# A change to a kernel

A Trainium2 kernel in raw Bass for eight cores. Each change is traced through the code before it is run; then its result is given, and at the end why.

## The inputs

The reference program's inputs, by name, type and shape, before any split over the cores:

~~~text
L0_attn_x: float32 [8, 2048, 1024]
L0_attn_Wq: float32 [1024, 1024]
L0_attn_Wk: float32 [1024, 1024]
L0_attn_Wv: float32 [2048, 1024]
L0_attn_Wg: float32 [2048, 1024]
L0_attn_Wgk1: float32 [32, 1024]
L0_attn_Wgk2: float32 [1024, 32]
L0_attn_bgk2: float32 [1024]
L0_attn_Wout: float32 [1024, 2048]
L0_attn_rms_w: float32 [512]
L0_ffn_router_w: float32 [8, 1024]
L0_ffn_w1: float32 [1024, 16384]
L0_ffn_w2: float32 [16384, 1024]
L0_c: float32 [8, 1024]
L0_wmod: float32 [1024, 6144]
~~~

## The kernel

This version passes the check below. Parts that the changes do not touch are left out, as marked.

~~~python
import contextlib
import numpy as np
import ml_dtypes
import concourse.bass as bass
import concourse.mybir as mybir
from concourse.bass_utils import run_bass_kernel_spmd
F32 = mybir.dt.float32
BF16 = mybir.dt.bfloat16
I32 = mybir.dt.int32
U32 = mybir.dt.uint32
AF = mybir.ActivationFunctionType
ALU = mybir.AluOpType
AX = mybir.AxisListType
N = 2048
D = 1024
# ... lines 16 to 18 left out
NCH = 16
# ... lines 20 to 22 left out
ROW = D + 8
NSLOT = 39
NQA = 20
BIG = 1 << 22
# ... lines 27 to 32 stand in the diff
        take_a = s < NLEAD or (s - NLEAD) % 2 == 1
        if take_a and a == NQA:
# ... lines 35 to 44 left out
SEQ = slot_order()
QUEUE = [q for q, n in SEQ]
TURN = [n for q, n in SEQ]
# ... lines 48 to 54 stand in the diff
    wqk_d = dram("WqkT", [8, 128, 2048], F32)
    wv_d = dram("WvT", [8, 128, 2048], F32)
# ... lines 57 to 61 left out
    w1_d = dram("w1t", [8192, 2048], F32)
    w2_d = dram("w2t", [8192, 2048], F32)
    c_d = dram("cT", [128, 8], F32)
    wmod_d = dram("wmod", [D, 6 * D], F32)
# ... lines 66 to 68 left out
    y_d = dram("y", [N + NDUMP, D], F32, kind="ExternalOutput")
    w1b_d = nc.dram_tensor("w1b", [6144, 2048], BF16).ap()
    w2b_d = nc.dram_tensor("w2b", [6144, 2048], BF16).ap()
    rows_d = nc.dram_tensor("xrows", [NE * CAP, ROW // 2], I32).ap()
    w1g_d = w1b_d.rearrange("(r c) n -> r (c n)", c=2)
    w2g_d = w2b_d.rearrange("(r c) n -> r (c n)", c=2)
# ... lines 75 to 81 stand in the diff
                off = place[0]
                place[0] = off + (size + 31) // 32 * 32
            return nc.alloc_sbuf_tensor_at(nm, [128, cols], dt, offset=off)[:, :], off
# ... lines 85 to 87 left out
        wo, o_wo = at("wo", 16384, BF16)
# ... lines 89 to 105 stand in the diff
        kd = [kd0, kd1]
        qeT, o_qeT = at("qeT", 1024, BF16)
        kdT, _ = at("kdT", 1024, BF16)
        v, _ = at("v", 2048, BF16)
# ... lines 110 to 116 stand in the diff
        junk, _ = at("junk", 512, BF16)
        consb, _ = at("consb", 768, BF16)
        consf, _ = at("consf", 448, F32)
# ... lines 120 to 126 stand in the diff
        mods, _ = at("mods", 32, F32)
        ebl, _ = at("ebl", 8 * NCH, F32)
        sm, _ = at("sm", 160, F32)
        mxi, _ = at("mxi", 8, U32)
        posi, _ = at("posi", 8, I32)
        maskb, _ = at("maskb", 8, BF16)
        run, _ = at("run", 8, F32)
        sbuf_end = place[0]
        assert sbuf_end <= 229344, sbuf_end
        st1, mv1, rs1 = sm[:, 0:12], sm[:, 12:14], sm[:, 14:15]
        st2, mv2, rs2 = sm[:, 16:28], sm[:, 28:30], sm[:, 30:31]
# ... lines 138 to 146 left out
        w2q = [wv, wo]
# ... lines 148 to 154 stand in the diff
        ta, _ = at("ta", 320, F32, o_Sb)
        tb_, _ = at("tb", 320, F32, o_Sb + 1280)
# ... lines 157 to 163 left out
        es, sst, rem, ofs = tab("es", 40), tab("sst", 40), tab("rem", 40), tab("ofs", 40)
        chg, wof, gix = tab("chg", 40), tab("wof", 40), tab("gix", 40)
        val, pad = tab("val", 40), tab("pad", 40)
        gidx, widx = tab("gidx", 40, I32), tab("widx", 160, I32)
        gate, geq, sidx = tab("gate", 4), tab("geq", 4), tab("sidx", 4, I32)
        val0, gidx0 = tab("val0", 1), tab("gidx0", 1, I32)
# ... lines 170 to 176 stand in the diff
        eps, mln16, one = consf[:, 0:1], consf[:, 1:2], consf[:, 2:3]
# ... lines 178 to 183 left out
        R = [ps("R%d" % i, [128, 512], F32)[:, :] for i in range(3)]
        SA = ps("SA", [128, 512], F32)[:, :]
        SB = ps("SB", [128, 512], F32)[:, :]
        OB = [ps("O%d" % i, [128, 512], F32)[:, :] for i in range(2)]
        T = ps("T", [128, 1024], BF16)[:, :]
        Th2 = [OB[0].bitcast(BF16), OB[1].bitcast(BF16)]
        Y2 = [SA, SB]
# ... lines 191 to 199 stand in the diff
        d_m3 = sem("d_m3")
# ... lines 201 to 203 left out
        d_wg = [sem("d_wg%d" % k) for k in range(8)]
# ... lines 205 to 211 stand in the diff
        d_w1f = [[sem("d_w1f%d%d" % (q, j)) for j in range(4)] for q in range(2)]
# ... lines 213 to 216 left out
        t_m3 = sem("t_m3")
# ... lines 218 to 235 left out
        t_Th = sem("t_Th")
# ... lines 237 to 239 left out
        t_The = sem("t_The")
# ... lines 241 to 248 stand in the diff
        v_st1 = sem("v_st1")
        v_xn = sem("v_xn")
# ... lines 251 to 261 left out
        v_st2 = sem("v_st2")
        v_xn2 = sem("v_xn2")
# ... lines 264 to 279 left out
        a_gl = sem("a_gl")
# ... lines 281 to 287 left out
        a_Sb = sem("a_Sb")
# ... lines 289 to 292 left out
        p_x1 = sem("p_x1")
        p_z = sem("p_z")
        def has(c):
            return 0 <= c < NCH
        def out_of(i):
            return i - 1 if i > 1 else -1
        with nc.Block() as block:
            @block.sync
            def _(sp):
                sp.dma_start(out=consb, in_=consb_d).then_inc(d_c, 16)
# ... lines 303 to 331 stand in the diff
                for k in range(8):
                    g.dma_start(out=mst1[k], in_=wmod_d[k * 128:(k + 1) * 128, 0:2048]).then_inc(d_m1[k], 16)
# ... lines 334 to 354 left out
                def first_w1(q, js=range(4)):
                    for j in js:
                        r0 = 7168 * q + j * 256
                        g.dma_start(out=w1q[q][:, j * 4096:(j + 1) * 4096].rearrange("p (c n) -> p c n", c=2),
                                    in_=w1_d[r0:r0 + 256, :].rearrange("(p c) n -> p c n", c=2)).then_inc(d_w1f[q][j], 16)
                def first_w2(q, js=range(4)):
                    for j in js:
# ... lines 362 to 376 stand in the diff
                                    op=ALU.add).then_inc(p_x1, 1)
                def scatter_rows(c):
                    g.wait_ge(v_idx, c + 1)
                    for t in range(2):
# ... lines 381 to 394 stand in the diff
                        g.wait_ge(t_v, 64)
# ... lines 396 to 409 stand in the diff
                scatter_rows(14)
# ... lines 411 to 416 stand in the diff
                        out=rowg[s % 4].bitcast(I32), out_offset=None, in_=rows_d,
                        in_offset=bass.IndirectOffsetOnAxis(gidx[:, c:c + 1] if s > 0 else gidx0, 0),
                        bounds_check=rows_end, oob_is_err=False).then_inc(d_row[s % 4], 16)
                def gather_w1(s, j):
                    c = 4 * ORDER[s] + j
                    g.indirect_dma_start(
# ... lines 423 to 449 stand in the diff
                        if s > 0:
# ... lines 451 to 453 left out
                    if s + 1 < NSLOT and NEXT[s + 1] is not None:
                        for j in range(4):
                            g.wait_ge(t_w1, 4 * (s + 1) + j + 1)
# ... lines 457 to 463 stand in the diff
                    if s < 2:
# ... lines 465 to 468 left out
                    g.indirect_dma_start(
                        out=y_d, out_offset=bass.IndirectOffsetOnAxis(sidx[:, s % 4:s % 4 + 1], 0),
                        in_=yb[s % 4], in_offset=None,
                        compute_op=ALU.add).then_inc(d_sa[s % 2], 16)
# ... lines 473 to 475 left out
            def _(pe):
# ... lines 477 to 479 left out
                for k in range(8):
                    pe.wait_ge(d_m1[k], 16)
                    for cc in range(16):
                        mm = pe.matmul(OB[1][:, cc:cc + 1], mst1[k][:, cc * 128:(cc + 1) * 128],
                                       siluc[:, k:k + 1], start=False, stop=(k == 7 and cc == 15))
                    mm.then_inc(t_m1, 1)
                def mod2_piece(k):
# ... lines 487 to 489 left out
                    for cc in range(24):
                        mm = pe.matmul(OB[1][:, 16 + cc:17 + cc], mst2[k % 5][:, cc * 128:(cc + 1) * 128],
                                       siluc[:, k:k + 1], start=False, stop=(k == 7 and cc == 23))
                    mm.then_inc(t_m2, 1)
                def gate_row(hf):
                    if hf > 0:
# ... lines 496 to 501 stand in the diff
                    if G < 2:
# ... lines 503 to 509 left out
                    if G > 0:
                        pe.wait_ge(a_Sb, 8 * (G - 1) + 2 * h + 2)
# ... lines 512 to 519 left out
                    if G < NCH - 1:
                        for j in range(2):
# ... lines 522 to 524 left out
                            mm = pe.matmul(SA if j == 0 else SB, kd[G % 2][:, kb * 128:(kb + 1) * 128],
                                           v[:, h * 512:(h + 1) * 512], start=True, stop=True)
                        mm.then_inc(t_st, 1)
                def transposes(dst, src, n, k0=0):
                    for k in range(n):
                        mm = pe.transpose(dst[:, k * 128:(k + 1) * 128],
                                          src[:, (k0 + k) * 128:(k0 + k + 1) * 128], identb)
                    return mm
                def scores():
                    for h in range(NH):
                        for j in range(2):
                            kb = 2 * h + j
                            mm = pe.matmul(R[2][:, h * 128:(h + 1) * 128], kdT[:, kb * 128:(kb + 1) * 128],
                                           qeT[:, kb * 128:(kb + 1) * 128], start=(j == 0), stop=(j == 1))
                    mm.then_inc(t_A, 1)
                def route(bank):
                    pe.wait_ge(d_rt, 16)
                    for k in range(8):
                        mm = pe.matmul(bank[:, 0:8], h2T[:, k * 128:(k + 1) * 128],
# ... lines 544 to 563 left out
                for i in range(-2, 15):
# ... lines 565 to 660 left out
                    if has(P):
# ... lines 662 to 672 left out
                        transposes(T, qe, 8).then_inc(t_Tqe, 1)
# ... lines 674 to 676 left out
                        transposes(T, kd[P % 2], 8).then_inc(t_Tkd, 1)
# ... lines 678 to 680 left out
                        mod2_piece(5)
# ... lines 682 to 688 stand in the diff
                            pe.wait_ge(d_wg[k], 16)
                            for h in range(NH):
                                mm = pe.matmul(GB0[h], hT[:, k * 128:(k + 1) * 128],
                                               wg[:, k * 2048 + h * 512:k * 2048 + h * 512 + 512],
                                               start=(k == 0), stop=(k == 7))
                                if k == 7:
                                    mm.then_inc(t_g, 1)
# ... lines 696 to 718 left out
                    if has(G):
                        pe.wait_ge(v_og, 4 * G + 4)
                        pe.wait_ge(v_ogT, 2 * G + 1)
                        transposes(T, sg, 8, 8).then_inc(t_Tog, 1)
# ... lines 723 to 729 left out
                    if has(L):
                        pe.wait_ge(v_xn, L + 1)
# ... lines 732 to 735 left out
                        transposes(T, xn, 8).then_inc(t_Tx, 1)
# ... lines 737 to 742 stand in the diff
                scores()
# ... lines 744 to 755 left out
                transposes(T, sg, 8).then_inc(t_Tog, 1)
                pe.wait_ge(v_og, 64)
                pe.wait_ge(v_ogT, 31)
                transposes(T, sg, 8, 8).then_inc(t_Tog, 1)
# ... lines 760 to 762 left out
                pe.wait_ge(v_U, 8 * (NCH - 1))
                out_half(1, SB)
                pe.wait_ge(v_xn2, 15)
                transposes(T, rowl[0], 8).then_inc(t_Th, 1)
# ... lines 767 to 771 left out
                pe.wait_ge(v_xn2, 16)
                transposes(T, rowl[1], 8).then_inc(t_Th, 1)
                pe.wait_ge(v_h2T, 16)
                pe.wait_ge(v_m, 31)
# ... lines 776 to 788 stand in the diff
                        pe.wait_ge(v_hT2, s)
                    transposes(T, rowg[s % 4], 8).then_inc(t_T2, 1)
                def first_product(s, j):
                    q = QUEUE[s]
                    if TURN[s] == 0:
                        pe.wait_ge(d_w1f[q][j], 16)
                    else:
                        pe.wait_ge(d_w1[q][j], 16 * TURN[s])
                    if 4 * s + j >= 3:
                        pe.wait_ge(a_he, 4 * s + j - 2)
                    for k in range(8):
                        w0 = j * 4096 + k * 512
                        mm = pe.matmul(R[(4 * s + j) % 3], hT2[s % 2][:, k * 128:(k + 1) * 128],
                                       w1q[q][:, w0:w0 + 512], start=(k == 0), stop=(k == 7))
                    mm.then_inc(t_w1, 1)
# ... lines 804 to 808 left out
                def second_product(s):
# ... lines 810 to 814 left out
                    for f in range(16):
# ... lines 816 to 822 left out
                        for hf in range(2):
                            w0 = f * 1024 + hf * 512
                            mm = pe.matmul(Y2[hf], heT[:, f * 128:(f + 1) * 128],
# ... lines 826 to 854 left out
            def _(act):
                seq = [0]
                def chained(inst):
                    inst.then_inc(a_self, 1)
                    seq[0] += 1
                    act.wait_ge(a_self, seq[0])
# ... lines 861 to 883 left out
                def state_copies(G, hs):
                    for h in hs:
                        act.wait_ge(t_o, 4 * G + h + 1)
                        for j in range(2):
                            kb = 2 * h + j
                            act.wait_ge(v_U, 8 * G + kb + 1)
                            act.activation(out=Sb[:, kb * 512:(kb + 1) * 512],
                                           in_=U[:, kb * 512:(kb + 1) * 512], func=AF.Copy,
                                           scale=ebl[:, G * 8 + kb:G * 8 + kb + 1]).then_inc(a_Sb, 1)
                def rstd2(c):
                    act.wait_ge(v_st2, c + 1)
                    chained(act.activation(out=lnv2, in_=mv2[:, 1:2], func=AF.Ln, bias=eps))
                    act.activation(out=rs2, in_=lnv2, func=AF.Exp, scale=-0.5).then_inc(a_r2, 1)
                def gate_exp(c):
                    act.wait_ge(v_d, c + 1)
                    act.activation(out=ee, in_=dd, func=AF.Exp).then_inc(a_gx, 1)
                for i in range(-2, 15):
                    L, P, G, O, Rr = i + 2, i + 1, i, out_of(i), i - 2
                    act.preload_act_table_set("natural_log_exp_and_others")
# ... lines 903 to 915 stand in the diff
                            squares(G, [0])
                        else:
                            square(G, 0)
                    if has(P):
                        for hf in range(2):
# ... lines 921 to 927 left out
                            act.activation(out=kd[P % 2][:, hf * 512:(hf + 1) * 512], in_=R[hf],
                                           func=AF.Exp).then_inc(a_em, 1)
# ... lines 930 to 990 left out
            def _(ve):
                seq = [0]
                def chained(inst):
                    inst.then_inc(v_self, 1)
                    seq[0] += 1
                    ve.wait_ge(v_self, seq[0])
                def col(c0, k):
                    return modc[:, c0 + k:c0 + k + 1]
                def clamp(out, src):
                    chained(ve.tensor_copy(out=mods[:, 0:8], in_=src))
                    chained(ve.tensor_single_scalar(out=mods[:, 8:16], in_=mods[:, 0:8], scalar=0.0,
                                                    op=ALU.is_ge))
                    chained(ve.tensor_scalar(out=mods[:, 8:16], in0=mods[:, 8:16], scalar1=2.0,
                                             scalar2=-1.0, op0=ALU.mult, op1=ALU.add))
                    chained(ve.tensor_tensor(out=mods[:, 16:24], in0=mods[:, 0:8], in1=mods[:, 8:16],
                                             op=ALU.mult))
                    chained(ve.tensor_single_scalar(out=mods[:, 16:24], in_=mods[:, 16:24], scalar=0.25,
                                                    op=ALU.max))
                    chained(ve.tensor_tensor(out=out, in0=mods[:, 16:24], in1=mods[:, 8:16],
                                             op=ALU.mult))
                def spread(c0, hf):
                    for k in range(4):
                        mm = ve.tensor_single_scalar(out=tmp[:, k * 128:(k + 1) * 128], in_=identf,
                                                     scalar=col(c0, hf * 4 + k), op=ALU.mult)
                    return mm
                def state(G, h):
# ... lines 1017 to 1019 left out
                    for j in range(2):
# ... lines 1021 to 1025 left out
                        else:
                            ve.wait_ge(a_Sb, 8 * (G - 1) + kb + 1)
                            e0 = (G - 1) * 8 + kb
                            ve.scalar_tensor_tensor(out=blk, in0=blk, scalar=ebl[:, e0:e0 + 1], in1=bank,
                                                    op0=ALU.mult, op1=ALU.add).then_inc(v_U, 1)
# ... lines 1031 to 1037 left out
                def stats(stt, mv, src):
                    ve.bn_stats(out=stt[:, 0:6], in_=src[:, 0:512])
                    chained(ve.bn_stats(out=stt[:, 6:12], in_=src[:, 512:1024]))
                    return ve.bn_aggr(out=mv, in_=stt)
                def evict_mod(dst, src, c_scale, c_bias):
                    for k in range(8):
                        mm = ve.tensor_scalar(out=dst[:, k * 128:(k + 1) * 128],
                                              in0=src[:, k * 128:(k + 1) * 128], scalar1=col(c_scale, k),
                                              scalar2=col(c_bias, k), op0=ALU.mult, op1=ALU.add)
                    return mm
                def normalize(L, P):
# ... lines 1049 to 1055 stand in the diff
                    if c + hf > 0:
                        ve.wait_ge(p_x1, 2 * c + hf)
# ... lines 1058 to 1066 left out
                                     op=ALU.mult).then_inc(v_am, 1)
                def stats2(c):
# ... lines 1069 to 1075 stand in the diff
                    if c > 0:
# ... lines 1077 to 1087 left out
                    ve.tensor_tensor(out=maskb, in0=oh[:, 0:8], in1=oh[:, 8:16],
                                     op=ALU.add).then_inc(v_mask, 1)
                def normalize2(c):
# ... lines 1091 to 1104 stand in the diff
                    chained(ve.tensor_tensor(out=meta[:, 1:2], in0=ee, in1=g1, op=ALU.mult))
                    ve.tensor_tensor(out=meta[:, 2:3], in0=g1, in1=meta[:, 1:2], op=ALU.subtract)
                    ve.tensor_copy(out=meta[:, 3:4], in_=ef[:, 0:1])
                    ve.tensor_copy(out=meta[:, 0:1], in_=tokc[:, c:c + 1])
                def evict_h2(c):
                    ve.wait_ge(t_Th, c + 1)
                    if c > 0:
                        ve.wait_ge(t_rt, c)
                    evict_mod(h2T, T, 32, 24).then_inc(v_h2T, 1)
# ... lines 1114 to 1124 left out
                def positions(c):
                    ve.wait_ge(t_rk, c + 1)
                    chained(ve.tensor_tensor(out=rk, in0=R[1][:, 0:8], in1=run, op=ALU.add))
                    ve.tensor_tensor(out=run, in0=run, in1=R[1][:, 8:16], op=ALU.add).then_inc(v_rk, 1)
# ... lines 1129 to 1131 left out
                                             op=ALU.mult))
# ... lines 1133 to 1139 stand in the diff
                ve.wait_ge(d_c, 64)
                chained(ve.tensor_copy(out=run, in_=eoff))
                for i in range(-2, 15):
                    L, P, G, O, Rr = i + 2, i + 1, i, out_of(i), i - 2
# ... lines 1144 to 1219 left out
                    if has(P):
                        ve.wait_ge(t_Tqe, P + 1)
                        ve.tensor_copy(out=qeT, in_=T).then_inc(v_qeT, 1)
# ... lines 1223 to 1232 stand in the diff
                        add_out(0, 0, SA)
# ... lines 1234 to 1244 left out
                    if has(L):
                        if L == 0:
                            ve.wait_ge(t_m1, 8)
                            ve.tensor_copy(out=modc[:, 0:8], in_=OB[1][:, 0:8])
                            chained(ve.tensor_scalar_add(modc[:, 8:16], OB[1][:, 8:16], 1.0))
                        ve.wait_ge(t_Tx, L + 1)
# ... lines 1251 to 1256 stand in the diff
                        stats2(0)
# ... lines 1258 to 1329 left out
                chained(ve.scalar_tensor_tensor(out=gix, in0=val, scalar=-float(BIG), in1=gix,
                                                op0=ALU.mult, op1=ALU.add))
                ve.tensor_single_scalar(out=gidx, in_=gix, scalar=float(BIG), op=ALU.add)
# ... lines 1333 to 1339 stand in the diff
                                                op0=ALU.mult, op1=ALU.add))
                ve.tensor_tensor(out=v3(widx, 4), in0=b3(wof, 4), in1=b2(wbase, 40),
                                 op=ALU.add).then_inc(v_tab, 1)
                def slot_columns(s):
# ... lines 1344 to 1346 left out
                    evict_mod(hT2[s % 2], T, 32, 24).then_inc(v_hT2, 1)
                def slot_meta(s):
# ... lines 1349 to 1352 left out
                    meta = rowg[c][:, 1024:1032].bitcast(F32)
                    chained(ve.tensor_tensor(out=geq[:, c:c + 1], in0=meta[:, 3:4], in1=es[:, o:o + 1],
                                             op=ALU.is_equal))
                    ve.tensor_scalar(out=gate[:, c:c + 1], in0=geq[:, c:c + 1], scalar1=meta[:, 2:3],
                                     scalar2=meta[:, 1:2], op0=ALU.mult, op1=ALU.add)
# ... lines 1358 to 1369 stand in the diff
                mm.then_inc(v_dgb, 1)
# ... lines 1371 to 1376 left out
                for s in range(NSLOT):
                    for u in range(2):
# ... lines 1379 to 1381 left out
                        ve.tensor_copy(out=heT[:, u * 1024:(u + 1) * 1024], in_=Th2[u]).then_inc(v_heT, 1)
# ... lines 1383 to 1411 left out
    cc = np.ascontiguousarray
# ... lines 1413 to 1469 left out
~~~

## The check

Each version is built for the chip and then run in the instruction-level simulator with its race detector on. The run must end, and the outputs must be finite and agree with the reference within bounds. A version can fail by a data race, a semaphore race, a deadlock, NaN or inf, wrong values, a read of memory that it has not written, or a refusal by the build. The simulator fills memory that was never written with NaN and refuses most reads of bytes that still belong to an earlier tile.

## Change 1, to the kernel above

~~~diff
--- before.py
+++ after.py
@@ -27,6 +27,7 @@
 NDUMP = 256
 NPRE = 48
 NLEAD = 3
+STORE = {1: 0, 2: 1, 3: 2, 5: 3, 6: 4, 4: 5}
 def slot_order():
     a, b, seq = 0, 0, []
     for s in range(NSLOT):
@@ -48,7 +49,7 @@
 ORDER = [n if q == 0 else NQA + n for q, n in SEQ]
 NEXT = [SEQ.index((q, n + 1)) if (q, n + 1) in SEQ else None for q, n in SEQ]
 def build_program():
-    nc = bass.Bass("TRN2", target_bir_lowering=False, dynamic_dma_scratch_size=8192)
+    nc = bass.Bass("TRN2", target_bir_lowering=False, dynamic_dma_scratch_size=4096)
     def dram(name, shape, dtype, kind="ExternalInput"):
         return nc.dram_tensor(name, shape, dtype, kind=kind).ap()
     x_d = dram("x", [N, D], F32)
@@ -75,7 +76,7 @@
     with contextlib.ExitStack() as st:
         ps = lambda nm, shape, dt: st.enter_context(nc.psum_tensor(nm, shape, dt))
         sem = lambda nm: st.enter_context(nc.semaphore(nm))
-        place = [8320]
+        place = [4224]
         def at(nm, cols, dt, off=None):
             size = cols * (2 if dt == BF16 else 4)
             if off is None:
@@ -89,17 +90,15 @@
         U, o_U = at("U", 4096, F32)
         Sb, o_Sb = at("Sb", 4096, BF16)
         gbc, _ = at("gbc", 1024, F32)
-        xln, o_xln = at("xln", 1024, F32)
-        xres0, o_xres = at("xres0", 1024, F32)
-        xres1, _ = at("xres1", 1024, F32)
-        xres = [xres0, xres1]
+        xb0, o_xres = at("xb0", 1024, F32)
+        xb = [xb0] + [at("xb%d" % j, 1024, F32)[0] for j in range(1, 4)]
         tmp, o_tmp = at("tmp", 512, F32)
         xn, o_xn = at("xn", 1024, BF16)
         gl, _ = at("gl", 1024, BF16, o_xn)
         hT, o_hT = at("hT", 1024, BF16)
         innerT, _ = at("innerT", 128, BF16)
-        ez, o_ez = at("ez", 1024, F32)
-        ogT, _ = at("ogT", 2048, BF16)
+        ez, o_ez = at("ez", 512, F32)
+        ogT, o_ogT = at("ogT", 2048, BF16)
         qe, o_qe = at("qe", 1024, BF16)
         kd0, _ = at("kd0", 1024, BF16)
         kd1, _ = at("kd1", 1024, BF16)
@@ -110,7 +109,8 @@
         sg, _ = at("sg", 2048, BF16)
         row0, _ = at("row0", ROW, BF16)
         row1, _ = at("row1", ROW, BF16)
-        row = [row0, row1]
+        row2, _ = at("row2", ROW, BF16)
+        row = [row0, row1, row2]
         zrow = row1[:, 0:1024].bitcast(F32)
         h2T, _ = at("h2T", 1024, BF16)
         am, _ = at("am", 512, BF16)
@@ -120,7 +120,7 @@
         wgk1, _ = at("wgk1", 256, BF16)
         wgk2, _ = at("wgk2", DK, BF16)
         rtw, _ = at("rtw", 64, BF16)
-        cT, _ = at("cT", 8, F32)
+        cT, _ = at("cT", 8, F32, o_tmp)
         siluc, _ = at("siluc", 8, BF16)
         rmsc, _ = at("rmsc", 4, F32)
         modc, _ = at("modc", 48, F32)
@@ -148,7 +148,7 @@
         yb = [at("yb%d" % i, 1024, F32, o_U + i * 4096)[0] for i in range(4)]
         gbs, _ = at("gbs", 1024, F32, o_U + 8192)
         he = [at("he%d" % i, 2048, BF16, o_Sb + i * 4096)[0] for i in range(2)]
-        heT, _ = at("heT", 2048, BF16, o_ez)
+        heT, _ = at("heT", 2048, BF16, o_ogT)
         rowg = [at("rg%d" % i, ROW, BF16, o_qeT + i * 2080)[0] for i in range(4)]
         hT2 = [at("hT2%d" % i, 1024, BF16, o_xres + i * 2048)[0] for i in range(2)]
         rowl = [at("rowl%d" % i, ROW, BF16, o_qe + i * 2080)[0] for i in range(2)]
@@ -170,7 +170,7 @@
         assert tplace[0] <= o_xn + 4096
         mst1 = [wo[:, k * 2048:(k + 1) * 2048] for k in range(8)]
         mst2 = [wo[:, k * 3072:(k + 1) * 3072] for k in range(5)]
-        mst3 = [at("mst3%d" % k, 1024, BF16, o_U + k * 2048)[0] for k in range(8)]
+        mst3, _ = at("mst3", 1024, BF16, o_ez)
         UT32, UTm, UTs = consb[:, 0:128], consb[:, 128:256], consb[:, 256:384]
         identb, ones128, onec = consb[:, 384:512], consb[:, 512:640], consb[:, 640:641]
         zcols = consb[:, 704:752]
@@ -191,9 +191,8 @@
         T32 = T.bitcast(F32)
         GB0 = [R[2], R[0], R[1], SA]
         d_c = sem("d_c")
-        d_x = sem("d_x")
-        d_xr = [sem("d_xr0"), sem("d_xr1")]
-        d_yst = [sem("d_yst0"), sem("d_yst1")]
+        d_x = [sem("d_x%d" % j) for j in range(4)]
+        d_yst = sem("d_yst")
         d_dump = sem("d_dump")
         d_m1 = [sem("d_m1%d" % k) for k in range(8)]
         d_m2 = [sem("d_m2%d" % k) for k in range(5)]
@@ -205,7 +204,8 @@
         d_wo = sem("d_wo")
         d_rt = sem("d_rt")
         d_pre = sem("d_pre")
-        d_sc = [sem("d_sc0"), sem("d_sc1")]
+        d_late = sem("d_late")
+        d_sc = [sem("d_sc%d" % j) for j in range(4)]
         d_row = [sem("d_row%d" % j) for j in range(4)]
         d_w1 = [[sem("d_w1%d%d" % (q, j)) for j in range(4)] for q in range(2)]
         d_w2 = [[sem("d_w2%d%d" % (q, j)) for j in range(4)] for q in range(2)]
@@ -241,8 +241,6 @@
         t_w1 = sem("t_w1")
         t_w2 = sem("t_w2")
         v_one = sem("v_one")
-        v_mod1 = sem("v_mod1")
-        v_mod2 = sem("v_mod2")
         v_dga = sem("v_dga")
         v_dgb = sem("v_dgb")
         v_gbc = sem("v_gbc")
@@ -303,29 +301,24 @@
                 sp.dma_start(out=consf, in_=consf_d).then_inc(d_c, 16)
                 sp.dma_start(out=cT, in_=c_d).then_inc(d_c, 16)
                 sp.dma_start(out=rmsc, in_=rms_d).then_inc(d_c, 16)
-                sp.dma_start(out=xln, in_=x_d[0:128, :]).then_inc(d_x, 16)
-                for i in range(-2, 17):
-                    O, X, L = i - 1, i + 1, i + 3
-                    if i == 1:
-                        sp.wait_ge(p_z, 1)
-                        for t in range(2):
-                            for hf in range(2):
-                                sp.dma_start(out=y_d[N + t * 128:N + (t + 1) * 128, hf * 512:(hf + 1) * 512],
-                                             in_=zrow).then_inc(d_dump, 16)
-                    if has(O):
-                        sp.wait_ge(p_x1, 2 * O + 2)
-                        sp.dma_start(out=y_d[O * 128:(O + 1) * 128, :], in_=xres[O % 2]).then_inc(d_yst[O % 2], 16)
-                    if i == 1:
-                        sp.wait_ge(v_xn, L)
-                        sp.dma_start(out=xln, in_=x_d[L * 128:(L + 1) * 128, :]).then_inc(d_x, 16)
-                    if has(X):
-                        if X > 1:
-                            sp.wait_ge(d_yst[X % 2], 16 * (X // 2))
-                            sp.wait_ge(v_xn2, X - 1)
-                        sp.dma_start(out=xres[X % 2], in_=x_d[X * 128:(X + 1) * 128, :]).then_inc(d_xr[X % 2], 16)
-                    if has(L) and i != 1:
-                        sp.wait_ge(v_xn, L)
-                        sp.dma_start(out=xln, in_=x_d[L * 128:(L + 1) * 128, :]).then_inc(d_x, 16)
+                def load_x(c):
+                    sp.dma_start(out=xb[c % 4], in_=x_d[c * 128:(c + 1) * 128, :]).then_inc(d_x[c % 4], 16)
+                load_x(0)
+                for c in range(1, 4):
+                    sp.wait_ge(v_xn, c)
+                    load_x(c)
+                sp.wait_ge(p_z, 1)
+                for t in range(2):
+                    for hf in range(2):
+                        sp.dma_start(out=y_d[N + t * 128:N + (t + 1) * 128, hf * 512:(hf + 1) * 512],
+                                     in_=zrow).then_inc(d_dump, 16)
+                for c in range(NCH):
+                    sp.wait_ge(p_x1, 2 * c + 2)
+                    sp.dma_start(out=y_d[c * 128:(c + 1) * 128, :], in_=xb[c % 4]).then_inc(d_yst, 16)
+                    if has(c + 4):
+                        sp.wait_ge(d_yst, 16 * (c + 1))
+                        sp.wait_ge(v_xn2, c + 1)
+                        load_x(c + 4)
             @block.gpsimd
             def _(g):
                 g.memset(zrow, 0.0).then_inc(p_z, 1)
@@ -362,15 +355,20 @@
                         r0 = 7168 * q + j * 256
                         g.dma_start(out=w2q[q][:, j * 4096:(j + 1) * 4096].rearrange("p (c n) -> p c n", c=2),
                                     in_=w2_d[r0:r0 + 256, :].rearrange("(p c) n -> p c n", c=2)).then_inc(d_w2f[q][j], 16)
+                def cast_piece(n, done):
+                    m = 8 + n // 2
+                    b = STORE[m // 8] * 8 + m % 8
+                    src, dst = (w1_d, w1b_d) if n % 2 == 0 else (w2_d, w2b_d)
+                    g.dma_start(out=dst[b * 128:(b + 1) * 128, :].rearrange("(a b) n -> b a n", b=16),
+                                in_=src[m * 128:(m + 1) * 128, :].rearrange("(a b) n -> b a n", b=16)
+                                ).then_inc(done, 16)
+                early = [n for n in range(2 * NPRE) if not (48 <= n < 64 and n % 2 == 1)]
+                late = [n for n in range(2 * NPRE) if 48 <= n < 64 and n % 2 == 1]
                 def precast(n0, n1):
-                    for n in range(n0, n1):
-                        m = 8 + n // 2
-                        src, dst = (w1_d, w1b_d) if n % 2 == 0 else (w2_d, w2b_d)
-                        g.dma_start(out=dst[(m - 8) * 128:(m - 7) * 128, :].rearrange("(a b) n -> b a n", b=16),
-                                    in_=src[m * 128:(m + 1) * 128, :].rearrange("(a b) n -> b a n", b=16)
-                                    ).then_inc(d_pre, 16)
+                    for n in early[n0:n1]:
+                        cast_piece(n, d_pre)
                 def residual(c, hf):
-                    xr = xres[c % 2]
+                    xr = xb[c % 4]
                     g.wait_ge(v_m, 2 * c + hf + 1)
                     g.tensor_tensor(out=xr[:, hf * 512:(hf + 1) * 512],
                                     in0=xr[:, hf * 512:(hf + 1) * 512], in1=tmp,
@@ -381,14 +379,17 @@
                         k = 2 * (c % 4) + t
                         g.indirect_dma_start(
                             out=rows_d, out_offset=bass.IndirectOffsetOnAxis(posi[:, k:k + 1], 0),
-                            in_=(row[c % 2] if c < 14 else rowl[c - 14]).bitcast(I32), in_offset=None).then_inc(d_sc[c % 2], 16)
-                precast(0, 5)
+                            in_=(row[c % 3] if c < 14 else rowl[c - 14]).bitcast(I32),
+                            in_offset=None).then_inc(d_sc[c % 4], 16)
+                precast(0, 4)
                 for i in range(1, 15):
                     O, Rr = i - 1, i - 2
-                    g.wait_ge(d_xr[O % 2], 16 * (O // 2 + 1))
                     residual(O, 0)
                     residual(O, 1)
-                    precast(5 + (i - 1) * 7, min(5 + i * 7, 2 * NPRE))
+                    if 3 <= i < 11:
+                        g.wait_ge(a_gl, 2 * (i + 1) + 2)
+                        g.dma_start(out=mst3, in_=wmod_d[(i - 3) * 128:(i - 2) * 128, 5120:6144]).then_inc(d_m3, 16)
+                    precast(4 + (i - 1) * 6, 4 + i * 6)
                     if i == 14:
                         g.wait_ge(t_k, 32)
                         first_w1(0)
@@ -396,14 +397,8 @@
                         first_w2(0)
                     if has(Rr):
                         scatter_rows(Rr)
-                g.wait_ge(a_Sb, 8 * 15)
-                for k in range(8):
-                    g.dma_start(out=mst3[k],
-                                in_=wmod_d[k * 128:(k + 1) * 128, 5120:6144]).then_inc(d_m3, 16)
-                g.wait_ge(d_xr[0], 16 * 8)
                 residual(14, 0)
                 residual(14, 1)
-                g.wait_ge(d_xr[1], 16 * 8)
                 residual(15, 0)
                 scatter_rows(13)
                 residual(15, 1)
@@ -411,6 +406,7 @@
                 scatter_rows(15)
                 rows_end = g.to_reg(NE * CAP - 1)
                 weights_end = g.to_reg(3071)
+                early_end = g.to_reg(2559)
                 def gather_rows(s):
                     c = ORDER[s]
                     g.indirect_dma_start(
@@ -423,27 +419,30 @@
                         out=w1q[QUEUE[s]][:, j * 4096:(j + 1) * 4096], out_offset=None, in_=w1g_d,
                         in_offset=bass.IndirectOffsetOnAxis(widx[:, c:c + 1], 0),
                         bounds_check=weights_end, oob_is_err=False).then_inc(d_w1[QUEUE[s]][j], 16)
+                def may_be_late(s):
+                    return TURN[s] >= (4 if QUEUE[s] == 0 else 3)
                 def gather_w2(s, j):
                     c = 4 * ORDER[s] + j
                     g.indirect_dma_start(
-                        out=w2q[QUEUE[s]][:, j * 4096:(j + 1) * 4096], out_offset=None, in_=w2g_d,
+                        out=w2q[QUEUE[s]][:, j * 4096:(j + 1) * 4096], out_offset=None,
+                        in_=w2g_d if may_be_late(s) else w2g_d[0:2560, :],
                         in_offset=bass.IndirectOffsetOnAxis(widx[:, c:c + 1], 0),
-                        bounds_check=weights_end, oob_is_err=False).then_inc(d_w2[QUEUE[s]][j], 16)
+                        bounds_check=weights_end if may_be_late(s) else early_end,
+                        oob_is_err=False).then_inc(d_w2[QUEUE[s]][j], 16)
                 g.wait_ge(v_g0, 1)
-                g.wait_ge(d_sc[0], 32 * 8)
-                g.wait_ge(d_sc[1], 32 * 8)
+                for j in range(4):
+                    g.wait_ge(d_sc[j], 32 * 4)
                 gather_rows(0)
                 g.wait_ge(v_tab, 1)
                 gather_rows(1)
                 gather_rows(2)
-                g.wait_ge(d_pre, 16 * 2 * NPRE)
+                g.wait_ge(d_pre, 16 * len(early))
                 for j in range(4):
                     g.wait_ge(t_w1, j + 1)
                     gather_w1(NEXT[0], j)
                 g.wait_ge(t_g, 64)
                 first_w1(1, (0, 1))
-                g.wait_ge(d_yst[0], 16 * 8)
-                g.wait_ge(d_yst[1], 16 * 8)
+                g.wait_ge(d_yst, 16 * NCH)
                 g.wait_ge(d_dump, 64)
                 for s in range(NSLOT):
                     if s + 3 < NSLOT:
@@ -457,7 +456,12 @@
                             gather_w1(NEXT[s + 1], j)
                     if s == 0:
                         first_w1(1, (2, 3))
+                    if s in (2, 3):
+                        for n in late[4 * (s - 2):4 * (s - 1)]:
+                            cast_piece(n, d_late)
                     if NEXT[s] is not None:
+                        if may_be_late(NEXT[s]):
+                            g.wait_ge(d_late, 16 * len(late))
                         for j in range(4):
                             g.wait_ge(t_w2, 4 * s + j + 1)
                             gather_w2(NEXT[s], j)
@@ -496,6 +500,12 @@
                         pe.wait_ge(v_gbc, 1)
                     pe.wait_ge(v_dga, hf + 1)
                     pe.matmul(OB[1], onesf, tmp, start=True, stop=True).then_inc(t_ga, 1)
+                def mod3_piece(k):
+                    pe.wait_ge(d_m3, 16 * (k + 1))
+                    for cc in range(8):
+                        mm = pe.matmul(R[1][:, 16 + cc:17 + cc], mst3[:, cc * 128:(cc + 1) * 128],
+                                       siluc[:, k:k + 1], start=True, stop=True)
+                    mm.then_inc(t_m3, 1)
                 def head(G, h):
                     n = 4 * G + h
                     ob = OB[0] if G < 2 else OB[h % 2]
@@ -682,7 +692,7 @@
                     if has(O):
                         pe.wait_ge(v_xn2, O + 1)
                         pe.wait_ge(v_kdT, P + 1)
-                        transposes(T, row[O % 2], 8).then_inc(t_Th, 1)
+                        transposes(T, row[O % 3], 8).then_inc(t_Th, 1)
                     if P == 0:
                         pe.wait_ge(a_v, 4)
                         for k in range(8):
@@ -737,6 +747,8 @@
                     if has(Rr):
                         pe.wait_ge(a_g, 4 * P + 3)
                         rank(Rr)
+                    if 3 <= i < 11:
+                        mod3_piece(i - 3)
                 pe.wait_ge(v_qeT, 16)
                 pe.wait_ge(v_kdT, 16)
                 pe.wait_ge(a_g, 64)
@@ -776,13 +788,6 @@
                 route(R[0])
                 pe.wait_ge(v_rk, 15)
                 rank(15)
-                pe.matmul(SA[:, 0:8], identb, zcols[:, 0:8], start=True, stop=False)
-                pe.wait_ge(d_m3, 128)
-                for k in range(8):
-                    for cc in range(8):
-                        mm = pe.matmul(SA[:, cc:cc + 1], mst3[k][:, cc * 128:(cc + 1) * 128],
-                                       siluc[:, k:k + 1], start=False, stop=(k == 7 and cc == 7))
-                mm.then_inc(t_m3, 1)
                 def slot_transposes(s):
                     pe.wait_ge(d_row[s % 4], 16 * (s // 4 + 1))
                     if s > 0:
@@ -903,13 +908,17 @@
                     if i == 2:
                         rstd2(0)
                     if has(P):
+                        if 4 <= i < 12:
+                            act.wait_ge(t_m3, i - 3)
                         for hf in range(2):
                             act.wait_ge(t_gk2, 2 * P + hf + 1)
-                            act.activation(out=ez[:, hf * 512:(hf + 1) * 512], in_=R[1 + hf], func=AF.Exp,
+                            if 2 * P + hf > 0:
+                                act.wait_ge(a_gl, 2 * P + hf)
+                            act.activation(out=ez, in_=R[1 + hf], func=AF.Exp,
                                            scale=-1.0).then_inc(a_e, 1)
                             act.wait_ge(a_e, 2 * P + hf + 1)
                             act.activation(out=gl[:, hf * 512:(hf + 1) * 512],
-                                           in_=ez[:, hf * 512:(hf + 1) * 512], func=AF.Ln,
+                                           in_=ez, func=AF.Ln,
                                            bias=one).then_inc(a_gl, 1)
                     if has(G):
                         if G < 2:
@@ -1049,7 +1058,7 @@
                     ve.wait_ge(a_r1, L + 1)
                     if has(P):
                         ve.wait_ge(t_ebl, P + 1)
-                    ve.tensor_scalar(out=xn, in0=xln, scalar1=mv1[:, 0:1], scalar2=rs1,
+                    ve.tensor_scalar(out=xn, in0=xb[L % 4], scalar1=mv1[:, 0:1], scalar2=rs1,
                                      op0=ALU.subtract, op1=ALU.mult).then_inc(v_xn, 1)
                 def add_out(c, hf, bank):
                     ve.wait_ge(t_out, 2 * c + hf + 1)
@@ -1069,7 +1078,7 @@
                     ve.wait_ge(p_x1, 2 * c + 2)
                     if c > 0:
                         ve.wait_ge(a_r2, c)
-                    stats(st2, mv2, xres[c % 2]).then_inc(v_st2, 1)
+                    stats(st2, mv2, xb[c % 4]).then_inc(v_st2, 1)
                 def top2(c):
                     ve.wait_ge(v_lg, c + 1)
                     chained(ve.max(out=mx8, in_=lgt))
@@ -1091,14 +1100,14 @@
                     ve.wait_ge(a_r2, c + 1)
                     if c == 1:
                         ve.wait_ge(d_dump, 64)
-                    if 1 < c < 14:
-                        ve.wait_ge(d_sc[c % 2], 32 * (c // 2))
-                        ve.wait_ge(t_Th, c - 1)
-                    ve.tensor_scalar(out=(row[c % 2] if c < 14 else rowl[c - 14])[:, 0:1024], in0=xres[c % 2],
+                    if 2 < c < 14:
+                        ve.wait_ge(d_sc[(c - 3) % 4], 32 * ((c - 3) // 4 + 1))
+                        ve.wait_ge(t_Th, c - 2)
+                    ve.tensor_scalar(out=(row[c % 3] if c < 14 else rowl[c - 14])[:, 0:1024], in0=xb[c % 4],
                                      scalar1=mv2[:, 0:1], scalar2=rs2, op0=ALU.subtract,
                                      op1=ALU.mult).then_inc(v_xn2, 1)
                 def row_gates(c):
-                    meta = (row[c % 2] if c < 14 else rowl[c - 14])[:, 1024:1032].bitcast(F32)
+                    meta = (row[c % 3] if c < 14 else rowl[c - 14])[:, 1024:1032].bitcast(F32)
                     ve.wait_ge(a_gx, c + 1)
                     chained(ve.tensor_single_scalar(out=den, in_=ee, scalar=1.0, op=ALU.add))
                     chained(ve.reciprocal(out=g1, in_=den))
@@ -1133,7 +1142,7 @@
                     chained(ve.tensor_reduce(out=pos2, in_=sel.rearrange("p (a e) -> p a e", a=2),
                                              axis=AX.X, op=ALU.add))
                     if c > 3:
-                        ve.wait_ge(d_sc[c % 2], 32 * (c // 2 - 1))
+                        ve.wait_ge(d_sc[c % 4], 32 * (c // 4))
                     ve.tensor_copy(out=posi[:, 2 * (c % 4):2 * (c % 4) + 2],
                                    in_=pos2).then_inc(v_idx, 1)
                 ve.memset(innerT[32:33, :], 1.0).then_inc(v_one, 1)
@@ -1223,10 +1232,10 @@
                         ve.wait_ge(t_Tkd, P + 1)
                         ve.tensor_copy(out=kdT, in_=T).then_inc(v_kdT, 1)
                     if has(L):
-                        ve.wait_ge(d_x, 16 * (L + 1))
+                        ve.wait_ge(d_x[L % 4], 16 * (L // 4 + 1))
                         if L > 0:
                             ve.wait_ge(a_r1, L)
-                        stats(st1, mv1, xln).then_inc(v_st1, 1)
+                        stats(st1, mv1, xb[L % 4]).then_inc(v_st1, 1)
                     if has(O):
                         evict_h2(O)
                     if i == 1:
@@ -1251,6 +1260,13 @@
                         if has(P):
                             ve.wait_ge(t_g, 4 * P + 4)
                         evict_mod(hT, T, 8, 0).then_inc(v_hT, 1)
+                    if 3 <= i < 11:
+                        ve.wait_ge(t_m3, i - 2)
+                        if i == 3:
+                            chained(ve.tensor_copy(out=modc[:, 40:48], in_=R[1][:, 16:24]))
+                        else:
+                            chained(ve.tensor_tensor(out=modc[:, 40:48], in0=modc[:, 40:48],
+                                                     in1=R[1][:, 16:24], op=ALU.add))
                     if has(Rr):
                         positions(Rr)
                     if i == 1:
@@ -1333,7 +1349,12 @@
                 ve.tensor_scalar(out=pad, in0=val, scalar1=nptd, scalar2=ptd, op0=ALU.mult, op1=ALU.add)
                 chained(ve.memset(chg[:, 0:1], 0.0))
                 chained(ve.tensor_tensor(out=chg, in0=chg, in1=okb, op=ALU.mult))
-                ve.tensor_scalar(out=wof, in0=es, scalar1=512.0, scalar2=float(BIG - 512),
+                chained(ve.scalar_tensor_tensor(out=wof, in0=es, scalar=5.0, in1=es,
+                                                op0=ALU.is_lt, op1=ALU.add))
+                for t in range(2):
+                    chained(ve.scalar_tensor_tensor(out=wof, in0=es, scalar=4.0, in1=wof,
+                                                    op0=ALU.is_equal, op1=ALU.add))
+                ve.tensor_scalar(out=wof, in0=wof, scalar1=512.0, scalar2=float(BIG - 1024),
                                  op0=ALU.mult, op1=ALU.add)
                 chained(ve.memset(chg[:, NQA:NQA + 1], 0.0))
                 chained(ve.scalar_tensor_tensor(out=wof, in0=chg, scalar=-float(BIG), in1=wof,
@@ -1358,12 +1379,11 @@
                     ve.tensor_scalar(out=sidx[:, c:c + 1], in0=meta[:, 0:1], scalar1=val[:, o:o + 1],
                                      scalar2=pad[:, o:o + 1], op0=ALU.mult, op1=ALU.add).then_inc(v_meta, 1)
                 ve.wait_ge(v_tab, 1)
-                ve.wait_ge(d_yst[0], 16 * 8)
-                ve.wait_ge(d_yst[1], 16 * 8)
+                ve.wait_ge(d_yst, 16 * NCH)
                 slot_columns(0)
                 slot_meta(0)
-                ve.wait_ge(t_m3, 1)
-                clamp(modc[:, 40:48], SA[:, 0:8])
+                clamp(modc[:, 40:48], modc[:, 40:48])
+                ve.wait_ge(a_Sb, 8 * (NCH - 1))
                 for k in range(8):
                     mm = ve.tensor_single_scalar(out=gbs[:, k * 128:(k + 1) * 128], in_=identf,
                                                  scalar=col(40, k), op=ALU.mult)
~~~

### Trace

1. Hunks in order.
- `STORE` permutes the w1b/w2b blocks.
- Scratch 8192 to 4096; `place` 8320 to 4224.
- `xln`, `xres0`, `xres1` become `xb[0..3]`; `ez` is halved; `row2` added; `cT` moves to `o_tmp`, `heT` to `o_ogT`, `mst3` to `o_ez`.
- Semaphores: `d_x[4]`, a single `d_yst`, `d_late`, `d_sc[4]`; `v_mod1`/`v_mod2` go.
- The SP load/store loop is rewritten. Gpsimd gets early/late casts, `mst3` pieces inside its loop, and bounded w2 gathers.
- PE: `mod3_piece` into `R[1]` columns 16 to 23; the SA product is removed.
- ACT: `ez` is reused per half and waits on `t_m3`.
- Vector: new row waits, `modc[:, 40:48]` summed in the loop, `wof` remapped, a wait on `a_Sb` before `gbs`.

2. Space. `xb` adds 4096 bytes, `row2` adds 2080 (2064 rounded to 32), `ez` gives back 2048, `cT` 32, and the start offset 4096. The sum is 0, so `sbuf_end` is unchanged and the assert holds. 4224 is 4096 + 128, as 8320 was 8192 + 128. The Trainium skill gives no descriptor count against which 4096 could be tested.

3. Do the new aliases hold? `mst3` is 2048 bytes and `ez` is 2048; `heT` and `ogT` are both 4096. `cT` is read to make `siluc`; `tmp` is first written from `modc`, which comes through PE products that read `siluc`, so the order is carried. `heT` is written after PE transposes into `OB`, which follow the last output product reading `ogT` in PE order; the Trainium skill (PSUM page) states that matmuls complete in program order. Whether unseen lines place something else at `o_ez` cannot be told.

4. SP loop. Loads 1 to 3 wait for `v_xn` 1 to 3, given at i=-2, -1, 0; chunk 3 is needed at i=1. For c=0: wait `p_x1` 2, store, `d_yst` 16, `v_xn2` 1, load chunk 4. Vector needs `d_x[0]` at 32 in iteration i=2, in the `has(L)` block. Does `normalize2(0)` come earlier? `rstd2(0)` stands at the start of ACT's i=2 and `stats2(0)` at the end of i=1, and `evict_h2` follows the stats without `normalize2` between, so chunk O's normalization lies before that block. In general load c+4 needs iteration c+1 and is consumed in iteration c+2. Last trip: c=11 loads 15; c=12 to 15 only store, and the later waits ask for 256, the full total. No cycle.

5. Does gpsimd touch `xb` before its load lands, now that the `d_xr` waits are gone? `residual` waits `v_m`, given by vector after it waited `d_x[L % 4]` for that chunk. The load is thereby ordered. Reloading waits on the store, and on `v_xn2` for vector's last read.

6. Rows. `normalize2(c)` for c=3 waits `d_sc[0]` 32 (chunk 0's two scatters) and `t_Th` 1. For c=7: `d_sc[0]` 64, chunk 4. For c=13: `d_sc[2]` 96, chunk 10, and `t_Th` 11. `posi` at c=4 waits `d_sc[0]` 32; at c=15, `d_sc[3]` 96. A later scatter on a semaphore is issued only after `positions` waited for the earlier one, so no count can be filled by the wrong chunk. The end asks 128 on each: four chunks of 32.

7. `ez` and `mst3`. At i=3 gpsimd waits `a_gl` 10, which is both halves of P=4. PE waits `d_m3` 16 and gives `t_m3` 1; ACT at i=4 waits `t_m3` 1 before writing `ez`. At i=10, `a_gl` 24, `d_m3` 128, `t_m3` 8; ACT at i=11 waits 8. Within ACT each overwrite waits `a_gl` for the previous Ln. The next piece's DMA follows an `a_gl` that follows `t_m3`, so `d_m3` has one transfer in flight.

8. Can that loop deadlock? At the end of iteration i PE needs gpsimd past `residual(i-1)`; PE itself waited `v_xn2` O+1 earlier in the iteration, which needs those residuals. Gpsimd's scatter of the preceding iteration needs `positions(i-3)`, done by vector in iteration i-1. `a_gl` precedes the `a_g` that PE's `rank` already waits for. Vector's `t_m3` wait stands before `positions(Rr)`, and PE's `rank(Rr)` precedes the piece, so neither needs the other's later half. No cycle.

9. PSUM `R[1]`. After `rank`, PE writes columns 16 to 23 while `positions` would like columns 0 to 15. Could they collide? Vector waits `t_m3` i-2 first, so it reads nothing until the piece has ended. ACT's use of `R[1]` as the third gate bank ended with `a_g` 4P+3. Vector's sum is chained and comes before `positions`, whose reads PE must already wait out before refilling the bank. Those PE wait lines are left out. `start=True` clears bits, not data, so rank's columns survive.

10. Weight values. `wof` before scaling: e=1 gives 2, 2 gives 3, 3 gives 4, 5 gives 5, 6 gives 6, 4 gives 1-for-`is_lt` + 4 + 2 = 7. Less 2, these are 0, 1, 2, 3, 4, 5, equal to `STORE`. With `chg` 0 the index stays near `BIG` and is skipped. Everything is below 2^24, so fp32 is exact.

11. Late casts. Odd n from 49 to 63 are m=32 to 39, block 5, w2b rows 5120 to 6143, gathered rows 2560 to 3071. `len(early)` is 88; `precast` ends at 4+14*6=88. Slots 0 to 2 are A, 3 is B0, 4 is A3, 6 is A4, 7 is B2, 9 is B3. The first late gather is A4 at s=4, after casts at s=2 and 3, and waits 128. Earlier gathers read only `w2g_d[0:2560]`, so they do not overlap the cast. Expert 4 comes at turn 4 or later in A and 3 or later in B; the deciding table lines are left out.

12. Gate columns. `modc[:, 40:48]` is copied at i=3, then added to through i=10, eight products in all. `clamp` copies its source first, so in place is safe. `gbs` overlies `U`; the removed gpsimd wait is replaced by vector's `ve.wait_ge(a_Sb, 8 * (NCH - 1))`, 120, reached by G=14.

13. Weighing. No fault is found in the printed lines. The riskiest new access is the `mst3` DMA over `ez`, closed by `g.wait_ge(a_gl, 2 * (i + 1) + 2)` with ACT's `act.wait_ge(t_m3, i - 3)`. What remains open is the smaller scratch and the unseen lines around `R[1]` and the aliases. The forecast is a pass.

Verdict before the run: it passes the check (chance of passing: 79 in 100).

### Result

The version passed the check. It also gave the right result on a Trainium2 chip.

## Why change 1 passed

A near version failed with a semaphore race:

~~~text
SemaphoreRace: DVE (I-15066) waits for semaphore $137 d_sc2 >= 128, which can be met by Pool (I-494) (incremented it to 112), Pool (I-496) (incremented it to 128) and also by Pool (I-540) (incremented it to 144), Pool (I-542) (incremented it to 160): on hardware the wait may pass after either.
~~~

From that version to this one (the hunks that bear on the fault; 14 others are left out):

~~~diff
--- before.py
+++ after.py
@@ -204,5 +205,6 @@
         d_rt = sem("d_rt")
         d_pre = sem("d_pre")
-        d_sc = [sem("d_sc%d" % j) for j in range(3)]
+        d_late = sem("d_late")
+        d_sc = [sem("d_sc%d" % j) for j in range(4)]
         d_row = [sem("d_row%d" % j) for j in range(4)]
         d_w1 = [[sem("d_w1%d%d" % (q, j)) for j in range(4)] for q in range(2)]
@@ -376,11 +381,14 @@
                             out=rows_d, out_offset=bass.IndirectOffsetOnAxis(posi[:, k:k + 1], 0),
                             in_=(row[c % 3] if c < 14 else rowl[c - 14]).bitcast(I32),
-                            in_offset=None).then_inc(d_sc[c % 3], 16)
-                precast(0, 5)
+                            in_offset=None).then_inc(d_sc[c % 4], 16)
+                precast(0, 4)
                 for i in range(1, 15):
                     O, Rr = i - 1, i - 2
                     residual(O, 0)
                     residual(O, 1)
-                    precast(5 + (i - 1) * 7, min(5 + i * 7, 2 * NPRE))
+                    if 3 <= i < 11:
+                        g.wait_ge(a_gl, 2 * (i + 1) + 2)
+                        g.dma_start(out=mst3, in_=wmod_d[(i - 3) * 128:(i - 2) * 128, 5120:6144]).then_inc(d_m3, 16)
+                    precast(4 + (i - 1) * 6, 4 + i * 6)
                     if i == 14:
                         g.wait_ge(t_k, 32)
@@ -415,19 +420,22 @@
                         in_offset=bass.IndirectOffsetOnAxis(widx[:, c:c + 1], 0),
                         bounds_check=weights_end, oob_is_err=False).then_inc(d_w1[QUEUE[s]][j], 16)
+                def may_be_late(s):
+                    return TURN[s] >= (4 if QUEUE[s] == 0 else 3)
                 def gather_w2(s, j):
                     c = 4 * ORDER[s] + j
                     g.indirect_dma_start(
-                        out=w2q[QUEUE[s]][:, j * 4096:(j + 1) * 4096], out_offset=None, in_=w2g_d,
+                        out=w2q[QUEUE[s]][:, j * 4096:(j + 1) * 4096], out_offset=None,
+                        in_=w2g_d if may_be_late(s) else w2g_d[0:2560, :],
                         in_offset=bass.IndirectOffsetOnAxis(widx[:, c:c + 1], 0),
-                        bounds_check=weights_end, oob_is_err=False).then_inc(d_w2[QUEUE[s]][j], 16)
+                        bounds_check=weights_end if may_be_late(s) else early_end,
+                        oob_is_err=False).then_inc(d_w2[QUEUE[s]][j], 16)
                 g.wait_ge(v_g0, 1)
-                g.wait_ge(d_sc[0], 32 * 6)
-                g.wait_ge(d_sc[1], 32 * 5)
-                g.wait_ge(d_sc[2], 32 * 5)
+                for j in range(4):
+                    g.wait_ge(d_sc[j], 32 * 4)
                 gather_rows(0)
                 g.wait_ge(v_tab, 1)
                 gather_rows(1)
                 gather_rows(2)
-                g.wait_ge(d_pre, 16 * 2 * NPRE)
+                g.wait_ge(d_pre, 16 * len(early))
                 for j in range(4):
                     g.wait_ge(t_w1, j + 1)
@@ -1086,5 +1102,5 @@
                         ve.wait_ge(d_dump, 64)
                     if 2 < c < 14:
-                        ve.wait_ge(d_sc[c % 3], 32 * (c // 3))
+                        ve.wait_ge(d_sc[(c - 3) % 4], 32 * ((c - 3) // 4 + 1))
                         ve.wait_ge(t_Th, c - 2)
                     ve.tensor_scalar(out=(row[c % 3] if c < 14 else rowl[c - 14])[:, 0:1024], in0=xb[c % 4],
@@ -1127,5 +1143,5 @@
                                              axis=AX.X, op=ALU.add))
                     if c > 3:
-                        ve.wait_ge(d_sc[(c - 4) % 3], 32 * ((c - 4) // 3 + 1))
+                        ve.wait_ge(d_sc[c % 4], 32 * (c // 4))
                     ve.tensor_copy(out=posi[:, 2 * (c % 4):2 * (c % 4) + 2],
                                    in_=pos2).then_inc(v_idx, 1)
~~~

The tightest place is the count on the scatter semaphores. A wait is sound only if each later scatter's increment on its semaphore is ordered after the wait or after the increments that the wait counts.

In the near version chunks 2, 5, 8, 11 and 14 share `d_sc[2]`. Of its Vector waits, only `positions(15)` asks `d_sc[2]` for 128: (15 - 4) % 3 = 2 and 32 * (11 // 3 + 1) = 128. That means chunk 11, whose scatters are likely I-494 and I-496. Chunk 14's scatters, likely I-540 and I-542, wait only for `v_idx` 15, which `positions(14)` gives. So 144 and 160 can arrive before `positions(15)` has passed. `normalize2(14)` would have taken chunk 11's count earlier, but `if 2 < c < 14` leaves it out.

Here `ve.wait_ge(d_sc[c % 4], 32 * (c // 4))` makes `positions(15)` wait for 96 on `d_sc[3]`: chunks 3, 7 and 11. The next user is chunk 15, and `g.wait_ge(v_idx, c + 1)` holds it until `positions(15)` is done. The rule comes from the message; the DMA page of the Trainium skill gives the same warning for two DMAs in flight on one semaphore.

The trace in hindsight. The forecast was right. Step 6 decided it: "A later scatter on a semaphore is issued only after `positions` waited for the earlier one", which is the property the near version lacks. Recounted: 32, 64, 96 and 128 there, the space sum 0 in step 2, 88 early casts and 128 on `d_late` in step 11 all hold.

Step 9 rested on left-out PE lines and on a guess that the gate bank is free at `a_g` 4P+3. Steps 3 and 11 rested on unseen aliases and table lines. The result settles that the 4096 scratch and these aliases serve this input.

To carry over. When scatters in flight are spread over a ring of semaphores, check for each wait that the next increment on that semaphore is ordered after the wait or after the increments that the wait counts, and test the last chunks, where a range such as `2 < c < 14` drops an earlier wait.
